# A change to a kernel

A Trainium2 kernel in raw Bass. Each change is traced through the code before it is run; then its result is given, and at the end why.

## The inputs

From the reference program:

~~~python
kernel_name = 'mk_vit_tower_postln_d2_tok_img256_r4_d77a67'
~~~

The reference program's inputs, by name, type and shape:

~~~text
x: float32 [8, 1, 1024, 64]
L0_tok_d_gamma_batched: float32 [1024, 1024]
L0_tok_Wq: float32 [64, 64]
L0_tok_bq: float32 [64]
L0_tok_Wk: float32 [64, 64]
L0_tok_bk: float32 [64]
L0_tok_Wv: float32 [64, 64]
L0_tok_bv: float32 [64]
L0_tok_Wo: float32 [64, 64]
L0_tok_bo: float32 [64]
L0_tok_prelu_a: float32 []
L0_attn_in_proj_w: float32 [256, 64]
L0_attn_conv_w: float32 [128, 1, 4]
L0_attn_conv_b: float32 [128]
L0_attn_sel_w: float32 [48, 128]
L0_attn_dt_w: float32 [128, 16]
L0_attn_dt_b: float32 [128]
L0_attn_A: float32 [128, 16]
L0_attn_D_param: float32 [128]
L0_attn_out_w: float32 [64, 128]
L0_ffn_gate_w: float32 [64, 16]
L0_ffn_gate_b: float32 [16]
L0_ffn_w1: float32 [16, 64, 128]
L0_ffn_w2: float32 [16, 64, 128]
L0_ffn_w3: float32 [16, 128, 64]
L1_attn_w_qkv: float32 [192, 64]
L1_attn_w_proj: float32 [64, 64]
L1_attn_b_proj: float32 [64]
L1_attn_rel_bias: float32 [127]
L1_ffn_route_id: int32 [64]
L1_ffn_Wi: float32 [128, 64]
L1_ffn_bi: float32 [128]
L1_ffn_Wr: float32 [2, 16, 128, 128]
L1_ffn_br: float32 [2, 16, 128]
L1_ffn_Ws: float32 [2, 1, 128, 128]
L1_ffn_bs: float32 [2, 1, 128]
L1_ffn_Wo: float32 [64, 128]
L1_ffn_bo: float32 [64]
~~~

## The kernel

This version passes the check below. Parts that the changes do not touch are left out, as marked.

~~~python
from contextlib import ExitStack
import numpy as np
import concourse.bass as bass
from concourse import mybir
F32 = mybir.dt.float32
BF16 = mybir.dt.bfloat16
I32 = mybir.dt.int32
ALU = mybir.AluOpType
ACT = mybir.ActivationFunctionType
AX = mybir.AxisListType
P = 128
B, T, D = 8, 1024, 64
PAIRS = B // 2
NT = T // P
CH = 512
NC = T // CH
HT = NT // NC
NCH = 256
NN = T // NCH
E = 128
NS = 16
NX = 16
HID = 128
WS, H, HD = 64, 8, 8
NW = T // WS
LAYERS = 2
FFN_UNITS = NC * NX
# ... lines 28 to 46 left out
K_SPLIT = 1
HQ = 4
NM = NW // 2
EPS = 1e-5
SUM_STEPS = 6
WCOL = HID + 1
PER = dict(
# ... lines 54 to 57 left out
    dt_read=2, dt_exp=2, dt_ln=2, dt_ready=1, dt_late=NN, mid_late=1, u_ready=1, u_late=NN,
    b_ps=2 * NS, dA_ready=2 * NS, dbu_ready=2 * NS - len(POOL_DRIVES), b_copied=len(POOL_DRIVES),
    dbu_pool=len(POOL_DRIVES), scanned=2 * NS, hc_ready=2 * NS - 1, hc_last=NC,
    c_rows=2, c_stored=16 * 2, c_loaded0=16 * 11, c_loaded1=16 * 11, c_loaded2=16 * 10,
    y_summed=2 * NS + 1, y_copied=1, gated_y=2 * NC,
    logit_ps=1, top_diff=1, top_silu=1, gates_ready=1, gatesT_ps=1, gatesT_sb=1,
# ... lines 64 to 70 stand in the diff
    r_ready=2 * NC, squared=4 * NN, var_ps=4 * NN, rstd=4 * NN, h_ready=4 * NN,
)
def build_tower(nc, i, out):
    with ExitStack() as ctx:
        def sb(name, shape, dt=F32):
            return ctx.enter_context(nc.sbuf_tensor(name, shape, dt))
        sem = {n: ctx.enter_context(nc.semaphore(n)) for n in PER}
        loaded = ctx.enter_context(nc.semaphore("loaded"))
        zeroed = ctx.enter_context(nc.semaphore("zeroed"))
# ... lines 80 to 92 left out
        act_chain = ctx.enter_context(nc.semaphore("act_chain"))
# ... lines 94 to 109 left out
        gate_bd = sb("gate_bd", [P, 2 * NX])
        w12 = sb("w12", [P, 2, NX, HID])
        to_model = sb("to_model", [P, NX + 4, D])
        w3 = to_model[:, 0:NX]
        foT, out_wT = to_model[:, NX], to_model[:, NX + 1]
        projT = to_model[:, NX + 2:NX + 4]
        out_bias = sb("out_bias", [P, 2])
# ... lines 117 to 123 stand in the diff
        pick = sb("pick", [P, 2 * NS], BF16)
        route = sb("route", [1, B * NT], I32)
        ident = consts[:, 0:P]
        centre = consts[:, P:2 * P]
        average = consts[:, 2 * P:3 * P]
        head_mask = consts[:, 3 * P:3 * P + HQ]
        order = consts[:, 3 * P + HQ:3 * P + HQ + NX]
# ... lines 131 to 134 left out
        gate_row = rows[:, 0:NX]
        rel_row = rows[:, NX:NX + WS]
# ... lines 137 to 155 left out
        table = work[:, 0:LAYERS * NX * WCOL].rearrange("p (l e c) -> p l e c", l=LAYERS, e=NX)
        wsT = scratch[:, 6, 0:LAYERS * HID].rearrange("p (l c) -> p l c", l=LAYERS)
        in_src = scratch[:, 10, 0:E]
        out_sum = scratch[:, 7, 0:(NX + 4) * D // 2].rearrange("p (a b) -> p a b", a=NX + 4)
        logits, logits2, hit, pick1, pick2, gates = [
            xc[:, k // 4, (k % 4) * 256:(k % 4 + 1) * 256].rearrange("p (g e) -> p g e", e=NX)
# ... lines 162 to 167 left out
        gates4 = sb("gates4", [P, NT, 4, 2 * NX], BF16)
        ident_bf = sb("ident_bf", [P, P], BF16)
        gates32 = gates.rearrange("p (t g) e -> p t (g e)", g=2)
        gates_left = zs[:, 1, 0:NT * 2 * NX].rearrange("p (t x) -> p t x", t=NT)
        gatesT = zs[:, 0, 0:CH].bitcast(BF16)
        vb = sb("vb", [P, NW, H // 2, 2, 2, HD + 1])
        q_sb, k_sb = scratch[:, 7], scratch[:, 8]
        rmax = sb("rmax", [P, 2, 2 * H])
        rsum = sb("rsum", [P, 2, H])
        ps = ctx.enter_context(nc.psum_tensor("ps", [P, 8, CH], F32))
# ... lines 178 to 192 left out
        kb = scratch[:, 3:7].rearrange("p a b -> p (a b)").rearrange("p (w h k) -> p w h k", w=NW, h=HQ)
        WIN = [slice(NW // NC * c, NW // NC * (c + 1)) for c in range(NC)]
        TOK = [slice(CH * c, CH * (c + 1)) for c in range(NC)]
# ... lines 196 to 225 left out
        def x_gated(j):
            return scratch[:, 2, (j % 2) * CH:(j % 2 + 1) * CH]
        def ffn_in(l, g):
            return scratch[:, 2 * l + g]
        def rest_of(g):
# ... lines 231 to 237 stand in the diff
            return norm_chunk(RES_BANK[k], c)
        def res_bias(k):
            return (None, None, out_bias[:, 0:1], out_bias[:, 1:2])[k]
        R_COUNT = (0, None, None, NC)
        def at(pair, name, n):
            return pair * PER[name] + n
# ... lines 244 to 248 left out
        def _(sp):
            sp.wait_ge(zeroed, 1)
# ... lines 251 to 255 left out
                sp.dma_start(dst, src).then_inc(mix_loaded, 16)
            sp.dma_start(xT[:, :], i["x_first"]).then_inc(sem["x_loaded"], 16)
            sp.wait_ge(zeroed, 2)
            for s in range(NT):
                sp.dma_start(decayT[:, s, :], i["decayT"][:, s, :]).then_inc(decay_loaded[s], 16)
# ... lines 261 to 267 stand in the diff
                (av_bd[0:D, 0:D], i["avT"]), (av_bd[D:P, D:P], i["avT"]),
                (projT[0:D, 0, :], i["projT"]), (projT[D:P, 1, :], i["projT"]), (route[:, :], i["route"]),
            ]:
                sp.dma_start(dst, src).then_inc(loaded, 16)
            sp.wait_ge(table_ready, LAYERS)
            sp.dma_start(table_dram, table).then_inc(sem["stored"], 16)
            def move(pair, more):
# ... lines 275 to 288 left out
                sp.wait_ge(sem["h_ready"], at(pair, "h_ready", NN))
# ... lines 290 to 292 left out
                for g in range(2):
                    for j in range(NT):
                        expert = sp.value_load(route[:, bass.ds(pair * (2 * NT) + (g * NT + j), 1)],
                                               min_val=0, max_val=NX - 1)
# ... lines 297 to 299 left out
                sp.wait_ge(sem["h_ready"], at(pair, "h_ready", 4 * NN))
# ... lines 301 to 306 left out
        def _(pool):
            pool.memset(wq_bd[:, :], 0.0)
            pool.memset(wk_bd[:, :], 0.0)
            pool.memset(wvo_bd[:, :], 0.0).then_inc(zeroed, 1)
            pool.memset(gate_bd[:, :], 0.0)
# ... lines 312 to 319 stand in the diff
            pool.wait_ge(mix_loaded, 16 * MIX_LOADS)
            for l in range(LAYERS):
                pool.tensor_tensor(wsT[:, l, :], wsT[:, l, :], ident, ALU.add).then_inc(shared_ready, 1)
            pool.wait_ge(mix_loaded, 16 * MIX_LOADS)
            pool.wait_ge(shared_ready, LAYERS)
            for l in range(LAYERS):
                t = table[:, l, :, 0:HID]
                pool.tensor_tensor(t, t, wsT[:, l, :].unsqueeze(1).to_broadcast([P, NX, HID]), ALU.add)
                t = table[:, l, :, HID]
                pool.tensor_scalar(t, t, v("bs", l), None, ALU.add).then_inc(table_ready, 1)
            pool.wait_ge(loaded, 16 * LOADS)
            pool.tensor_tensor(in_x[:, :, :], in_x[:, :, :],
                               in_src[:, :].unsqueeze(1).to_broadcast([P, LAGS, E]), ALU.mult).then_inc(conv_folded, 1)
            half = D // 2
            pool.tensor_tensor(out_sum, to_model[:, :, 0:half], to_model[:, :, half:D],
                               ALU.add).then_inc(out_centred, 1)
            for k in range(1, SUM_STEPS):
                half //= 2
                pool.wait_ge(out_centred, k)
                pool.tensor_tensor(out_sum[:, :, 0:half], out_sum[:, :, 0:half], out_sum[:, :, half:2 * half],
                                   ALU.add).then_inc(out_centred, 1)
            pool.wait_ge(out_centred, SUM_STEPS)
            pool.tensor_scalar(out_sum[:, :, 0], out_sum[:, :, 0], 1.0 / D, 1.0, ALU.mult, ALU.mult)\
                .then_inc(out_centred, 1)
            pool.wait_ge(out_centred, SUM_STEPS + 1)
            pool.tensor_tensor(to_model[:, :, :], to_model[:, :, :],
                               out_sum[:, :, 0:1].to_broadcast([P, NX + 4, D]),
                               ALU.subtract).then_inc(out_centred, 1)
            for pair in range(PAIRS):
                for k in range(2 * NS - 1):
                    if k in U_LATE:
                        c = U_LATE.index(k)
                        cols = slice(c * NCH, (c + 1) * NCH)
                        pool.wait_ge(sem["dt_late"], at(pair, "dt_late", c + 1))
                        pool.tensor_tensor(u[:, 1, cols], dt[:, 1, cols], xc[:, 1, cols],
                                           ALU.mult).then_inc(sem["u_late"], 1)
# ... lines 356 to 359 left out
                    pool.tensor_tensor(hc_slot(k), hs_slot(k), c_slot(k), ALU.mult).then_inc(sem["hc_ready"], 1)
                    if k + 4 in POOL_DRIVES:
                        j = k + 4
                        pool.wait_ge(sem["u_ready"], at(pair, "u_ready", 1))
                        if j >= NS:
                            pool.wait_ge(sem["u_late"], at(pair, "u_late", NN))
                        n_ = POOL_DRIVES.index(j) + 1
                        pool.wait_ge(sem["b_copied"], at(pair, "b_copied", n_))
                        pool.tensor_tensor(b_sb, u[:, j // NS, :], b_sb, ALU.mult).then_inc(sem["dbu_pool"], 1)
                for m in range(NM):
                    pool.wait_ge(sem["row_max"], at(pair, "row_max", m + 1))
                    if m >= 2:
                        pool.wait_ge(sem["att_exp"], at(pair, "att_exp", m - 1))
                    pool.tensor_tensor(
                        att_shift(m).rearrange("p (a b) -> p a b", b=WS),
# ... lines 375 to 380 stand in the diff
            pe.matmul(ps[0:D, 4, 0:D], wvT[:, :], wo_tok[:, :], start=True, stop=True)
            pe.matmul(ps[D:P, 4, 0:D], wvT[:, :], wo_tok[:, :], start=True, stop=True)
            pe.matmul(ps[:, 5, 0:D], v("bv")[0:D].to_broadcast([D, P]), wo_tok[:, :], start=True, stop=True)
            pe.matmul(ps[:, 6, 0:2], centre, vec[:, VEC["b_proj"]:VEC["b_proj"] + 2], start=True, stop=True)
            pe.matmul(ps[:, 7, 0:E], sel_dt[:, :], dt_wT[:, :], start=True, stop=True).then_inc(fold_ps, 1)
            for pair in range(PAIRS):
                mm = pe.matmul
                def norm(k, chunks=range(NN)):
                    for c in chunks:
                        pe.wait_ge(sem["squared"], at(pair, "squared", NN * k + c + 1))
                        mm(ps[:, VAR_BANKS[k][c], 0:NCH], average, sq[:, c * NCH:(c + 1) * NCH], start=True, stop=True)\
                            .then_inc(sem["var_ps"], 1)
                pe.wait_ge(sem["x_loaded"], at(pair, "x_loaded", 16))
                for c in range(NC):
                    mm(ps[:, c, :], wq_bd[:, :], xT[:, c * CH:(c + 1) * CH], start=True, stop=True)\
                        .then_inc(sem["q_ps"], 1)
                pe.wait_ge(pair_done, pair + 1)
                for c in range(NC):
                    mm(ps[:, 2 + c, :], wk_bd[:, :], xT[:, c * CH:(c + 1) * CH], start=True, stop=True)\
                        .then_inc(sem["k_ps"], 1)
                pe.wait_ge(fold_sb, 1)
                for t in range(NT):
                    m = mm(ps[:, 6 + t // 4, (t % 4) * P:(t % 4 + 1) * P], xT[:, t * P:(t + 1) * P], wvo_bd[:, :],
# ... lines 404 to 406 left out
                def scores(n):
# ... lines 408 to 414 left out
                    for g in range(2):
                        half = slice(D * g, D * g + D)
                        m = mm(ps[:, UNIT_BANK[n % 3] + g, :], k_tok[half, s * P:(s + 1) * P],
                               q_tok[half, c * CH:(c + 1) * CH], start=True, stop=True)
# ... lines 419 to 421 left out
                for n in range(UNITS):
# ... lines 423 to 427 left out
                    for g in range(2):
                        half = slice(D * g, D * g + D)
                        m = mm(ps[half, 4 + c, :], vw[:, s, half], scratch[:, n % 4, g * CH:(g + 1) * CH],
# ... lines 431 to 435 left out
                for c in range(NC):
                    pe.wait_ge(sem["h0_ready"], at(pair, "h0_ready", c + 1))
                    for lag in range(LAGS):
                        for g in range(2):
                            half = slice(D * g, D * g + D)
                            m = mm(ps[:, 2 * g + c, :], in_x[half, lag, :],
                                   padded_even[half, PAD + c * CH - lag:PAD + c * CH - lag + CH],
                                   start=(lag == 0), stop=(lag == LAGS - 1))
                    m.then_inc(sem["xin_ps"], 1)
                    for g in range(2):
                        half = slice(D * g, D * g + D)
                        m = mm(ps[:, 4 + 2 * g + c, :], in_z[half, :], h[0][half, c * CH:(c + 1) * CH],
                               start=True, stop=True)
                    m.then_inc(sem["z_ps"], 1)
                for g in range(2):
# ... lines 451 to 453 left out
                    for c in range(NC):
                        m = mm(ps[:, SEL_BANK[g] + c, :], selT[:, :], xc[:, g, c * CH:(c + 1) * CH], start=True, stop=True)
                    m.then_inc(sem["sel_ps"], 1)
                    for c in range(NC):
                        m = mm(ps[:, DT_BANK[g] + c, :], w_dt[:, :], xc[:, g, c * CH:(c + 1) * CH],
                               start=True, stop=True)
                    m.then_inc(sem["dt_ps"], 1)
                def spread_b(i):
# ... lines 462 to 471 left out
                    for c in range(NC):
                        m = mm(ps[:, c, :], pick[:, n:n + 1].to_broadcast([P, P]),
                               bc[:, g, c * CH:(c + 1) * CH], start=True, stop=True)
                    m.then_inc(sem["b_ps"], 1)
                def sum_states(k):
# ... lines 477 to 484 left out
                    if n in SKIP_AT:
                        pe.wait_ge(skip_ready, 1)
                        c = SKIP_AT.index(n)
                        mm(ps[:, 6 + c, :], skip[:, :], xc[:, g, c * CH:(c + 1) * CH], start=False, stop=False)
                    for c in range(NC):
# ... lines 490 to 493 left out
                        m = mm(ps[:, 6 + c, :], ident, hc_slot(k)[:, c * CH:(c + 1) * CH],
# ... lines 495 to 499 left out
                for k in range(2 * NS + LAG):
# ... lines 501 to 505 left out
                    if k == 2 * NS:
                        pe.wait_ge(sem["dbu_ready"], at(pair, "dbu_ready", PER["dbu_ready"]))
                        for c in range(NC):
                            mm(ps[:, c, :], centre, h[0][:, c * CH:(c + 1) * CH], start=True, stop=True)
# ... lines 510 to 513 left out
                for c in range(NC):
                    mm(ps[0:D, c, :], out_wT, u[:, 0, c * CH:(c + 1) * CH], start=False, stop=True,
                       skip_group_check=True)
                for c in range(NC):
                    pe.wait_ge(sem["gated_y"], at(pair, "gated_y", NC + 1 + c))
                    mm(ps[D:P, c, :], out_wT, u[:, 1, c * CH:(c + 1) * CH], start=False, stop=True,
                       skip_group_check=True).then_inc(sem["r_ready"], 1)
                norm(0)
                for t in range(NT):
                    pe.wait_ge(sem["h_ready"], at(pair, "h_ready", t * P // NCH + 1))
                    m = mm(ps[:, 6, t * 2 * NX:(t + 1) * 2 * NX], h[1][:, t * P:(t + 1) * P], gate_bd[:, :],
                           start=True, stop=True)
                m.then_inc(sem["logit_ps"], 1)
                def first(j):
                    c, e = divmod(j, NX)
# ... lines 529 to 532 left out
                    for g in range(2):
                        half = slice(D * g, D * g + D)
                        m = mm(ps[:, first_bank(j) + g, :], w12[half, 0, e, :], h[1][half, c * CH:(c + 1) * CH], start=True, stop=True)
                    m.then_inc(sem["h1_ps"], 1)
                def second(j):
                    e = j % NX
# ... lines 539 to 543 left out
                    for g in range(2):
                        half = slice(D * g, D * g + D)
                        m = mm(ps[:, 2 + g, :], w12[half, 1, e, :], x_gated(j)[half], start=True, stop=True)
                    m.then_inc(sem["h2_ps"], 1)
                def expert_out(j):
                    c, e = divmod(j, NX)
                    pe.wait_ge(sem["hidden"], at(pair, "hidden", j + 1))
                    for g in range(2):
                        m = mm(ps[D * g:D * g + D, 4 + c, :], w3[:, e, :], hidden_slot(j)[:, g, :],
                               start=False, stop=True, skip_group_check=True)
                    m.then_inc(sem["expert_ps"], 1)
                def spread_gate(j):
                    c, e = divmod(j, NX)
                    if j >= 2:
                        pe.wait_ge(sem["x_gated"], at(pair, "x_gated", j - 1))
                    for g in range(2):
                        r = g * NX + e
                        m = mm(ps[D * g:D * g + D, 6 + j % 2, :], pick[:, r:r + 1].to_broadcast([P, D]),
                               gatesT[:, c * CH:(c + 1) * CH], start=True, stop=True)
                    m.then_inc(sem["gate_ps"], 1)
                by_parity = av_bd[:, :].rearrange("p (c a d) -> p c a d", a=2, d=HD)
                def att_inputs(c):
                    pe.wait_ge(sem["h_ready"], at(pair, "h_ready", NN + NN // NC * (c + 1)))
                    mm(ps[:, K_BANK[c], :], ak_bd[:, :], h[2][:, TOK[c]], start=True, stop=True).then_inc(sem["ak_ps"], 1)
                    mm(ps[:, Q_BANK[c], :], aq_bd[:, :], h[2][:, TOK[c]], start=True, stop=True).then_inc(sem["aq_ps"], 1)
                    for w in range(NW // NC * c, NW // NC * (c + 1)):
                        for a in range(2):
                            m = mm(ps[D * a:D * a + D, 4 + c, (w % 8) * D:(w % 8 + 1) * D],
                                   h[2][:, w * WS:(w + 1) * WS], by_parity[:, :, a, :], start=True, stop=True)
                    m.then_inc(sem["av_ps"], 1)
                for c in range(NC):
                    mm(ps[:, 4 + c, :], ident, h[1][:, c * CH:(c + 1) * CH], start=True, stop=True)
# ... lines 576 to 578 left out
                for t in range(NT):
                    m = mm(ps[:, 6 + t // 4, (t % 4) * P:(t % 4 + 1) * P],
# ... lines 581 to 585 left out
                for j in range(FFN_UNITS + 1):
# ... lines 587 to 590 left out
                    if j == NORM_EARLY:
                        norm(1, range(NN // NC))
# ... lines 593 to 595 left out
                        spread_gate(j + 2)
                    if j == ATT_EARLY:
                        att_inputs(0)
                norm(1, range(NN // NC, NN))
                def att_scores(m_):
# ... lines 601 to 607 stand in the diff
                        w = 2 * m_ + ww
                        for g in range(2):
                            for hg in range(2):
                                r = slice(D * g + D // 2 * hg, D * g + D // 2 * (hg + 1))
                                last = mm(ps[D * g:D * g + D, hg, ww * HQ * WS:(ww + 1) * HQ * WS],
                                          q_sb[r, w * WS:(w + 1) * WS], kb[r, w].rearrange("p h k -> p (h k)"),
                                          start=True, stop=True)
                    last.then_inc(sem["att_ps"], 1)
                def att_turn(m_):
                    if m_ == 0:
                        pe.wait_ge(sem["k_blocks"], at(pair, "k_blocks", K_SPLIT * NC))
                        pe.wait_ge(sem["q_scaled"], at(pair, "q_scaled", NC))
                    pe.wait_ge(sem["att_exp"], at(pair, "att_exp", m_ + 1))
                    if m_:
                        pe.wait_ge(sem["probT_sb"], at(pair, "probT_sb", m_))
                    for b in range(2 * HQ):
                        last = pe.transpose(ps[:, 2 + b // HQ, (b % HQ) * P:(b % HQ + 1) * P],
                                            att_prob(m_)[:, b * P:(b + 1) * P], ident)
# ... lines 626 to 633 stand in the diff
                        o = ps[:, 4 + m_ % 2, ww * 144:(ww + 1) * 144].rearrange("p (g hp r) -> p g hp r", g=2, hp=H // 2)
                        for hp in range(H // 2):
                            b = hp // 2 * HQ + ww * 2 + hp % 2
                            last = mm(o[:, :, hp, :], att_probT(m_)[:, b * P:(b + 1) * P],
                                      vb[:, 2 * m_ + ww, hp].rearrange("p g a b -> p g (a b)"), start=True, stop=True)
# ... lines 639 to 642 left out
                def att_proj(m_):
                    pe.wait_ge(sem["outT_sb"], at(pair, "outT_sb", m_ + 1))
                    for ww in range(2):
                        col = (2 * m_ + ww) * WS
                        for g in range(2):
                            m = mm(ps[D * g:D * g + D, 6 + col // CH, col % CH:col % CH + WS], projT[:, ww, :],
                                   att_outT(m_)[:, g * WS:(g + 1) * WS], start=False, stop=True,
                                   skip_group_check=True)
                    m.then_inc(sem["proj_ps"], 1)
                att_scores(0)
                att_inputs(1)
                for s in range(1, NM + 5):
                    if s < NM:
                        att_scores(s)
                    if s == 1:
                        for c in range(NC):
                            mm(ps[:, 6 + c, :], ident, h[2][:, TOK[c]], start=True, stop=True)
                    if 0 <= s - 2 < NM:
                        att_turn(s - 2)
                    if 0 <= s - 3 < NM:
                        att_values(s - 3)
                    if 0 <= s - 4 < NM:
# ... lines 665 to 676 stand in the diff
                        for g in range(2):
                            name = ("f0_first", "f0_second", "l0_first", "l0_second")[2 * l + g]
                            pe.wait_ge(sem[name], at(pair, name, c + 1))
                            base = (4 if l == 0 else 0) + 2 * g
                            for t in range(c * HT, (c + 1) * HT):
                                m = mm(ps[:, base + c, (t % HT) * P:(t % HT + 1) * P], w_ring[:, l, g, t, 0:HID],
                                       ffn_in(l, g)[:, t * P:(t + 1) * P], start=True, stop=True)
                            m.then_inc(sem["l0_ps" if l == 0 else "l1_ps"], 1)
                for c in range(NC):
                    mm(ps[:, 4 + c, :], ident, h[3][:, c * CH:(c + 1) * CH], start=True, stop=True)
                for c in range(NC):
                    pe.wait_ge(sem["l1_first"], at(pair, "l1_first", c + 1))
                    pe.wait_ge(sem["l1_second"], at(pair, "l1_second", c + 1))
                    for g in range(2):
                        m = mm(ps[D * g:D * g + D, 4 + c, :], foT, ffn_in(2, g)[:, c * CH:(c + 1) * CH],
                               start=False, stop=True, skip_group_check=True)
                    m.then_inc(sem["r_ready"], 1)
                norm(3)
        @block.scalar
        def _(act):
# ... lines 697 to 704 left out
            act.activation(wvo_bd[0:D, 0:D], ps[0:D, 4, 0:D], ACT.Copy)
            act.activation(wvo_bd[D:P, D:P], ps[D:P, 4, 0:D], ACT.Copy)
            for g in range(2):
                act.activation(vo_row[:, g * D:(g + 1) * D], ps[:, 5, 0:D], ACT.Copy)
            act.activation(out_bias[:, :], ps[:, 6, 0:2], ACT.Copy)
            act.activation(w_dt[:, :], ps[:, 7, 0:E], ACT.Copy).then_inc(fold_sb, 1)
            for pair in range(PAIRS):
# ... lines 712 to 727 stand in the diff
                            act.wait_ge(sem["var_ps"], at(pair, "var_ps", NN * k + c + 1))
                            act.activation(rs[:, c * NCH:(c + 1) * NCH], ps[:, VAR_BANKS[k][c], 0:NCH], ACT.Ln,
                                           bias=v("eps")).then_inc(act_chain, 1)
                        if c > chunks.start:
                            cols = slice((c - 1) * NCH, c * NCH)
# ... lines 733 to 738 stand in the diff
                       .then_inc(sem["q_sb"], 1)
                for c in range(NC):
                    act.wait_ge(sem["retained"], at(pair, "retained", NT * (c + 1)))
                    act.activation(y_pos[:, c * CH:(c + 1) * CH], ps[:, 4 + c, :], ACT.Relu,
                                   bias=v("bo_tok")).then_inc(sem["y_pos"], 1)
                for c in range(NC):
                    cols = slice(c * CH, (c + 1) * CH)
# ... lines 746 to 753 left out
                def first_parts(g):
                    act.wait_ge(sem["sel_ps"], at(pair, "sel_ps", g + 1))
                    act.activation(bc[:, g, :], banks(SEL_BANK[g]), ACT.Copy).then_inc(sem["sel_hi"], 1)
# ... lines 757 to 776 left out
                def copy_b(j):
# ... lines 778 to 783 left out
                    act.activation(b_sb, banks(0), ACT.Copy).then_inc(sem["b_copied"], 1)
# ... lines 785 to 793 left out
                act.activation(c_rows(1), banks(SEL_BANK[1])[0:32], ACT.Copy).then_inc(sem["c_rows"], 1)
                decay(1)
                act.wait_ge(sem["sel_read"], at(pair, "sel_read", 2))
                act.activation(bc[D:P, 1, :], rest_of(1)[D:P], ACT.Copy).then_inc(sem["mid_late"], 1)
                for k in range(2, 2 * NS):
# ... lines 799 to 803 left out
                    if k == NS + 2:
                        act.wait_ge(sem["y_summed"], at(pair, "y_summed", NS))
                        act.wait_ge(sem["c_stored"], at(pair, "c_stored", 32))
                        act.activation(y_sum, banks(6), ACT.Copy).then_inc(sem["y_copied"], 1)
                    if k + 2 in POOL_DRIVES:
                        copy_b(k + 2)
                norm(0)
                for j in range(FFN_UNITS):
# ... lines 812 to 818 left out
                    if j == LEAD - 1:
                        act.wait_ge(sem["gatesT_ps"], at(pair, "gatesT_ps", 1))
                        act.activation(gatesT, banks(6), ACT.Copy).then_inc(sem["gatesT_sb"], 1)
                act.preload_act_table_set("natural_log_exp_and_others")
                norm(1, range(NN // NC))
                def att_inputs(c):
                    if c == 0:
                        act.wait_ge(sem["hidden"], at(pair, "hidden", ATT_EARLY))
                    act.wait_ge(sem["ak_ps"], at(pair, "ak_ps", c + 1))
                    act.activation(k_sb[:, TOK[c]], ps[:, K_BANK[c], :], ACT.Copy).then_inc(sem["k_copied"], 1)
                    for hh in range(K_SPLIT):
                        act.activation(kb[:, WIN[c], hh, :], ps[:, K_BANK[c], :].rearrange("p (a b) -> p a b", b=WS),
                                       ACT.Copy, scale=head_mask[:, hh:hh + 1]).then_inc(sem["k_blocks"], 1)
# ... lines 832 to 847 stand in the diff
                        if s >= 2:
                            act.wait_ge(sem["probT_ps"], at(pair, "probT_ps", s - 1))
                        act.activation(att_prob(s), att_shift(s), ACT.Exp).then_inc(sem["att_exp"], 1)
                    if 0 <= s - 1 < NM:
                        m_ = s - 1
# ... lines 853 to 855 left out
                        act.activation(att_probT(m_), banks(2), ACT.Copy).then_inc(sem["probT_sb"], 1)
                    if 0 <= s - 3 < NM:
                        m_ = s - 3
                        act.wait_ge(sem["outT_ps"], at(pair, "outT_ps", m_ + 1))
                        if m_ >= 2:
# ... lines 861 to 867 stand in the diff
                       .then_inc(sem["f0_first"], 1)
                for l in range(LAYERS):
                    name = "l0_ps" if l == 0 else "l1_ps"
                    for c in range(NC):
                        act.wait_ge(sem[name], at(pair, name, 2 * c + 1))
                        for t in range(c * HT, (c + 1) * HT):
                            m = act.activation(ffn_in(l + 1, 0)[:, t * P:(t + 1) * P],
                                               ps[:, (4 if l == 0 else 0) + c, (t % HT) * P:(t % HT + 1) * P],
                                               ACT.Relu, bias=w_ring[:, l, 0, t, HID:HID + 1])
                        m.then_inc(sem["l0_first" if l == 0 else "l1_first"], 1)
                norm(3)
                assert count[0] == per, count[0]
        @block.vector
        def _(dve):
            dve.wait_ge(padded, 1)
            for a in range(2):
                dve.memset(vb[D * a:D * a + D, :, :, :, a, HD:HD + 1], 1.0)
# ... lines 885 to 888 left out
            dve.tensor_scalar(skip[:, :], ident, v("D"), None, ALU.mult).then_inc(skip_ready, 1)
            for pair in range(PAIRS):
# ... lines 891 to 893 left out
                def norm(k, chunks=range(NN)):
                    for c in chunks:
                        cols = slice(c * NCH, (c + 1) * NCH)
                        r = res_chunk(k, c)
                        dve.wait_ge(sem["rstd"], at(pair, "rstd", NN * k + c + 1))
                        if k >= 2:
                            dve.scalar_tensor_tensor(out=h[k + 1][:, cols], in0=r, scalar=res_bias(k), in1=rs[:, cols],
                                                     op0=ALU.add, op1=ALU.mult).then_inc(sem["h_ready"], 1)
                        else:
                            dve.tensor_tensor(h[k + 1][:, cols], r, rs[:, cols], ALU.mult)\
                               .then_inc(sem["h_ready"], 1)
                for c in range(NC):
                    dve.wait_ge(sem["k_ps"], at(pair, "k_ps", c + 1))
                    dve.tensor_scalar(k_tok[:, c * CH:(c + 1) * CH], ps[:, 2 + c, :], v("bk"), None,
# ... lines 908 to 913 left out
                def shrink(c):
                    cols = slice(c * CH, (c + 1) * CH)
# ... lines 916 to 921 left out
                    dve.scalar_tensor_tensor(out=h[0][:, cols], in0=y_neg[:, cols], scalar=v("prelu"),
                                             in1=y_pos[:, cols], op0=ALU.mult, op1=ALU.add)\
                       .then_inc(sem["h0_ready"], 1)
                for n in range(UNITS):
# ... lines 926 to 933 left out
                    dve.tensor_tensor(scratch[:, n % 4].rearrange("p (g t) -> p g t", g=2), ps[:, b:b + 2, :],
                                      decayT[:, s, c * CH:(c + 1) * CH].unsqueeze(1).to_broadcast([P, 2, CH]),
                                      ALU.mult).then_inc(sem["masked"], 1)
# ... lines 937 to 952 left out
                split_low(0, slice(0, T))
# ... lines 954 to 956 left out
                dve.tensor_tensor(u[:, 0, :], dt[:, 0, :], xc[:, 0, :], ALU.mult).then_inc(sem["u_ready"], 1)
                dve.wait_ge(sem["u_ready"], at(pair, "u_ready", 1))
                def drive(k):
# ... lines 960 to 964 left out
                    if k == NS:
                        dve.wait_ge(sem["u_late"], at(pair, "u_late", NN))
                    dve.tensor_tensor(dbu_slot(k), u[:, k // NS, :], banks(0), ALU.mult)\
                       .then_inc(sem["dbu_ready"], 1)
                def scan(k):
# ... lines 970 to 976 left out
                    dve.tensor_tensor_scan(hs_slot(k), banks(dA_bank(k)), dbu_slot(k), 0.0,
                                           ALU.mult, ALU.add).then_inc(sem["scanned"], 1)
# ... lines 979 to 982 left out
                for k in range(1, 2 * NS):
# ... lines 984 to 986 left out
                    if k in LOW_LATE:
                        c = LOW_LATE.index(k)
                        dve.wait_ge(sem["mid_late"], at(pair, "mid_late", 1))
                        split_low(1, slice(c * CH, (c + 1) * CH))
                    if k in DT_LATE:
                        c = DT_LATE.index(k)
                        cols = slice(c * NCH, (c + 1) * NCH)
# ... lines 994 to 996 left out
                    if k in Y_GATED:
                        c = Y_GATED.index(k)
                        cols = slice(c * CH, (c + 1) * CH)
                        dve.wait_ge(sem["y_copied"], at(pair, "y_copied", 1))
                        dve.tensor_tensor(u[:, 0, cols], y_sum[:, cols], zs[:, 0, cols], ALU.mult)\
# ... lines 1002 to 1006 left out
                for c in range(NC):
                    cols = slice(c * CH, (c + 1) * CH)
                    dve.tensor_tensor(hc_slot(last)[:, cols], hs_slot(last)[:, cols], c_slot(last)[:, cols],
                                      ALU.mult).then_inc(sem["hc_last"], 1)
                for c in range(NC):
                    cols = slice(c * CH, (c + 1) * CH)
                    dve.wait_ge(sem["y_summed"], at(pair, "y_summed", 2 * NS + c))
                    dve.tensor_tensor(u[:, 1, cols], ps[:, 6 + c, :], zs[:, 1, cols], ALU.mult)\
                       .then_inc(sem["gated_y"], 1)
                norm(0)
                def multiply(j):
                    dve.wait_ge(sem["silu_ready"], at(pair, "silu_ready", j + 1))
                    dve.wait_ge(sem["h2_ps"], at(pair, "h2_ps", j + 1))
                    if j >= 2:
                        dve.wait_ge(sem["expert_ps"], at(pair, "expert_ps", j - 1))
                    dve.tensor_tensor(hidden_slot(j), silu_slot(j), ps[:, 2:4, :], ALU.mult).then_inc(sem["hidden"], 1)
                def gate(j):
                    c = j // NX
# ... lines 1025 to 1027 left out
                    dve.tensor_tensor(x_gated(j), h[1][:, c * CH:(c + 1) * CH], ps[:, 6 + j % 2, :],
                                      ALU.mult).then_inc(sem["x_gated"], 1)
                dve.wait_ge(sem["logit_ps"], at(pair, "logit_ps", 1))
                G = NT * 2
                def wide(t):
                    return t[:, :].unsqueeze(2).to_broadcast([P, G, NX])
                order_b = order.unsqueeze(1).to_broadcast([P, G, NX])
                then(dve.tensor_tensor(logits[:, :, :], ps[:, 6, 0:G * NX].rearrange("p (a b) -> p a b", a=G),
                                       gate_row.unsqueeze(1).to_broadcast([P, G, NX]), ALU.add))
                then(dve.tensor_reduce(m1[:, :], logits[:, :, :], AX.X, ALU.max))
                then(dve.tensor_tensor(hit[:, :, :], logits[:, :, :], wide(m1), ALU.is_equal))
                then(dve.tensor_tensor(hit[:, :, :], hit[:, :, :], order_b, ALU.mult))
                then(dve.tensor_reduce(mo[:, :], hit[:, :, :], AX.X, ALU.max))
                then(dve.tensor_tensor(pick1[:, :, :], order_b, wide(mo), ALU.is_equal))
                then(dve.scalar_tensor_tensor(out=logits2[:, :, :], in0=pick1[:, :, :], scalar=-3.0e38,
                                              in1=logits[:, :, :], op0=ALU.mult, op1=ALU.add))
# ... lines 1044 to 1047 left out
                then(dve.tensor_tensor(hit[:, :, :], hit[:, :, :], order_b, ALU.mult))
# ... lines 1049 to 1052 left out
                then(dve.tensor_tensor(g2[:, :], g2[:, :], g1[:, :], ALU.mult))
                then(dve.tensor_scalar(g1[:, :], g2[:, :], -1.0, 1.0, ALU.mult, ALU.add))
                then(dve.tensor_tensor(pick1[:, :, :], pick1[:, :, :], wide(g1), ALU.mult))
                then(dve.tensor_tensor(pick2[:, :, :], pick2[:, :, :], wide(g2), ALU.mult))
# ... lines 1057 to 1064 left out
                for j in range(FFN_UNITS):
# ... lines 1066 to 1068 left out
                    if j == NORM_EARLY:
                        norm(1, range(NN // NC))
                def k_blocks(c):
                    dve.wait_ge(sem["k_copied"], at(pair, "k_copied", c + 1))
                    for hh in range(K_SPLIT, HQ):
                        dve.tensor_scalar(kb[:, WIN[c], hh, :],
                                          k_sb[:, TOK[c]].rearrange("p (a b) -> p a b", b=WS),
                                          head_mask[:, hh:hh + 1], None, ALU.mult).then_inc(sem["k_blocks_dve"], 1)
                def bias_max(m_):
                    dve.wait_ge(sem["att_ps"], at(pair, "att_ps", m_ + 1))
                    if m_ >= 2:
                        dve.wait_ge(sem["shifted"], at(pair, "shifted", m_ - 1))
                    t1 = att_bias(m_).rearrange("p (a b) -> p a b", b=WS)
                    dve.tensor_tensor(t1, banks(0).rearrange("p (a b) -> p a b", b=WS),
                                      rel_row.unsqueeze(1).to_broadcast([P, 2 * H, WS]), ALU.add)\
                       .then_inc(sem["biased"], 1)
                    dve.wait_ge(sem["biased"], at(pair, "biased", m_ + 1))
                    dve.tensor_reduce(rmax[:, m_ % 2, :], t1, AX.X, ALU.max).then_inc(sem["row_max"], 1)
# ... lines 1087 to 1100 stand in the diff
                        dve.wait_ge(sem["normed"], at(pair, "normed", 2 * m_))
                    if m_ >= 2:
                        dve.wait_ge(sem["outT_ps"], at(pair, "outT_ps", m_ - 1))
                    o = ps[:, 4 + m_ % 2, 0:288].rearrange("p (w g h d) -> p w g h d", w=2, g=2, h=H)
                    for g in range(2):
                        half = slice(D * g, D * g + D)
                        m = dve.reciprocal(rsum[half, :, :], o[half, :, g, :, HD])
                        if g:
                            then(m)
                    for g in range(2):
                        half = slice(D * g, D * g + D)
                        dve.tensor_tensor(att_out(m_)[half].rearrange("p (w h d) -> p w h d", w=2, h=H),
                                          o[half, :, g, :, 0:HD],
                                          rsum[half, :, :].unsqueeze(3).to_broadcast([D, 2, H, HD]), ALU.mult)\
                           .then_inc(sem["normed"], 1)
                for s in range(1, NM + 3):
                    if s < NM:
# ... lines 1118 to 1120 left out
                norm(2)
                for c in range(NC):
                    dve.wait_ge(sem["f_in_ps"], at(pair, "f_in_ps", 2 * c + 2))
                    dve.tensor_scalar(ffn_in(0, 1)[:, c * CH:(c + 1) * CH], ps[:, 2 + c, :], v("bi"), 0.0,
                                      ALU.add, ALU.max).then_inc(sem["f0_second"], 1)
                for l in range(LAYERS):
                    name = "l0_ps" if l == 0 else "l1_ps"
                    for c in range(NC):
                        dve.wait_ge(sem[name], at(pair, name, 2 * c + 2))
                        for t in range(c * HT, (c + 1) * HT):
                            m = dve.tensor_scalar(ffn_in(l + 1, 1)[:, t * P:(t + 1) * P],
                                                  ps[:, (6 if l == 0 else 2) + c, (t % HT) * P:(t % HT + 1) * P],
                                                  w_ring[:, l, 1, t, HID:HID + 1], 0.0, ALU.add, ALU.max)
                        m.then_inc(sem["l0_second" if l == 0 else "l1_second"], 1)
                norm(3)
# ... lines 1136 to 1141 left out
def kernel(**a):
# ... lines 1143 to 1152 left out
    vecs = dict(
# ... lines 1154 to 1157 left out
        bs=a["L1_ffn_bs"].reshape(LAYERS, HID).T, eps=_np.full((P, 1), EPS, f32), one=_np.ones((P, 1), f32),
# ... lines 1159 to 1163 left out
    windows = _np.lib.stride_tricks.sliding_window_view(a["L1_attn_rel_bias"], WS)[::-1]
    rows = _np.concatenate([
        _np.broadcast_to(a["L0_ffn_gate_b"], (P, NX)),
        _np.concatenate([windows, windows])], axis=1)
    part = _np.arange(P)
    same = (part[:, None] // D == part[None, :] // D).astype(f32)
    head = (part[:, None] % (HQ * HD) // HD == _np.arange(HQ)[None, :]).astype(f32)
    consts = _np.concatenate([
        _np.eye(P, dtype=f32), _np.eye(P, dtype=f32) - same / D, same / D, head,
        _np.broadcast_to(NX - _np.arange(NX, dtype=f32), (P, NX))], axis=1)
# ... lines 1174 to 1184 left out
    arrays = dict(
# ... lines 1186 to 1194 left out
        aqT=qkv[0:D].T, akT=qkv[D:2 * D].T, avT=qkv[2 * D:3 * D].T, projT=a["L1_attn_w_proj"].T,
        fiT=a["L1_ffn_Wi"].T, foT=a["L1_ffn_Wo"].T, wsT=a["L1_ffn_Ws"].reshape(LAYERS, HID, HID).transpose(2, 0, 1),
# ... lines 1197 to 1211 left out
~~~

## The check

Each version is built for the chip and then run in the instruction-level simulator with its race detector on. The run must end, and the outputs must be finite and agree with the reference within bounds. A version can fail by a data race, a semaphore race, a deadlock, NaN or inf, wrong values, a read of memory that it has not written, or a refusal by the build. The simulator fills memory that was never written with NaN and refuses most reads of bytes that still belong to an earlier tile.

## Change 1, to the kernel above

~~~diff
--- before.py
+++ after.py
@@ -64,7 +64,7 @@
     h1_ps=FFN_UNITS, silu_ready=FFN_UNITS, gate_ps=FFN_UNITS, x_gated=FFN_UNITS, h2_ps=FFN_UNITS, hidden=FFN_UNITS,
     expert_ps=FFN_UNITS,
     aq_ps=NC, ak_ps=NC, av_ps=NC, k_copied=NC, q_scaled=NC, k_blocks=NC * K_SPLIT,
-    k_blocks_dve=NC * (HQ - K_SPLIT), v_blocks=4, v_blocks_dve=4, att_ps=NM, biased=NM, row_max=NM, shifted=NM, att_exp=NM,
+    k_blocks_dve=HQ - K_SPLIT, k_blocks_pool=HQ - K_SPLIT, v_blocks=4 * NC, att_ps=NM, biased=NM, row_max=NM, shifted=NM, att_exp=NM,
     probT_ps=NM, probT_sb=NM, pv_ps=NM, normed=NW, outT_ps=NM, outT_sb=NM, proj_ps=NM,
     f_in_ps=2 * NC, f0_first=NC, f0_second=NC, l0_ps=2 * NC, l1_ps=2 * NC, l0_first=NC, l0_second=NC,
     l1_first=NC, l1_second=NC,
@@ -117,7 +117,7 @@
         aq_bd = sb("aq_bd", [P, P])
         ak_bd = sb("ak_bd", [P, P])
         av_bd = sb("av_bd", [P, P])
-        fiT = sb("fiT", [P, 2, HID])
+        fiT = sb("fiT", [P, HID])
         c_dram = nc.dram_tensor("c_rows", (2, NS, T), F32, kind="Internal").ap()
         table_dram = nc.dram_tensor("routed_table", (P, LAYERS, NX, WCOL), F32, kind="Internal").ap()
         consts = sb("consts", [P, i["consts"].shape[1]])
@@ -231,7 +231,7 @@
             return scratch[:, 6] if g == 0 else y_sum
         SEL_BANK, DT_BANK = (0, 6), (2, 4)
         RES_BANK = (0, 4, 6, 4)
-        VAR_BANKS = ((2, 3, 4, 5), (0, 1, 6, 7), (0, 1, 2, 3), (6, 7, 2, 3))
+        VAR_BANKS = ((2, 3, 4, 5), (0, 1, 6, 7), (0, 1, 4, 5), (6, 7, 2, 3))
         def norm_chunk(bank, c):
             return banks(bank)[:, c * NCH:(c + 1) * NCH]
         def res_chunk(k, c):
@@ -261,7 +261,7 @@
             for dst, src in [
                 (in_src[0:D, :], i["in_xT"]), (in_src[D:P, :], i["in_xT"]), (in_x[:, :, :], i["taps"]), (in_z[0:D, :], i["in_zT"]), (in_z[D:P, :], i["in_zT"]), (selT[:, :], i["selT"]),
                 (pick[:, :], i["pick"]), (out_wT, i["out_wT"]), (w3, i["w3"]),
-                (foT, i["foT"]), (fiT[0:D, 0, :], i["fiT"]), (fiT[D:P, 1, :], i["fiT"]),
+                (foT, i["foT"]), (fiT[0:D, :], i["fiT"]), (fiT[D:P, :], i["fiT"]),
                 (gate_bd[0:D, 0:NX], i["gate_w"]), (gate_bd[D:P, NX:2 * NX], i["gate_w"]),
                 (aq_bd[0:D, 0:D], i["aqT"]), (aq_bd[D:P, D:P], i["aqT"]),
                 (ak_bd[0:D, 0:D], i["akT"]), (ak_bd[D:P, D:P], i["akT"]),
@@ -312,8 +312,7 @@
             pool.memset(aq_bd[:, :], 0.0)
             pool.memset(ak_bd[:, :], 0.0)
             pool.memset(av_bd[:, :], 0.0)
-            pool.memset(projT, 0.0)
-            pool.memset(fiT[:, :, :], 0.0).then_inc(zeroed, 1)
+            pool.memset(projT, 0.0).then_inc(zeroed, 1)
             pool.memset(vb[:, :, :, :, :, :], 0.0)
             pool.memset(padded_even[:, 0:PAD], 0.0).then_inc(padded, 1)
             pool.wait_ge(table_loaded, 16 * 2)
@@ -375,6 +374,13 @@
                         att_bias(m).rearrange("p (a b) -> p a b", b=WS),
                         rmax[:, m % 2, :].unsqueeze(2).to_broadcast([P, 2 * H, WS]),
                         ALU.subtract).then_inc(sem["shifted"], 1)
+                    if m == 1:
+                        pool.wait_ge(sem["k_copied"], at(pair, "k_copied", NC))
+                        for hh in range(K_SPLIT, HQ):
+                            pool.tensor_scalar(kb[:, WIN[1], hh, :],
+                                               k_sb[:, TOK[1]].rearrange("p (a b) -> p a b", b=WS),
+                                               head_mask[:, hh:hh + 1], None, ALU.mult)\
+                                .then_inc(sem["k_blocks_pool"], 1)
         @block.tensor
         def _(pe):
             pe.wait_ge(mix_loaded, 16 * MIX_LOADS)
@@ -601,7 +607,9 @@
                     c = 2 * m_ // (NW // NC)
                     pe.wait_ge(sem["q_scaled"], at(pair, "q_scaled", c + 1))
                     pe.wait_ge(sem["k_blocks"], at(pair, "k_blocks", K_SPLIT * (c + 1)))
-                    pe.wait_ge(sem["k_blocks_dve"], at(pair, "k_blocks_dve", (HQ - K_SPLIT) * (c + 1)))
+                    pe.wait_ge(sem["k_blocks_dve"], at(pair, "k_blocks_dve", HQ - K_SPLIT))
+                    if c:
+                        pe.wait_ge(sem["k_blocks_pool"], at(pair, "k_blocks_pool", HQ - K_SPLIT))
                     if m_:
                         pe.wait_ge(sem["biased"], at(pair, "biased", m_))
                     for ww in range(2):
@@ -626,8 +634,7 @@
                     last.then_inc(sem["probT_ps"], 1)
                 def att_values(m_):
                     pe.wait_ge(sem["probT_sb"], at(pair, "probT_sb", m_ + 1))
-                    pe.wait_ge(sem["v_blocks"], at(pair, "v_blocks", 4))
-                    pe.wait_ge(sem["v_blocks_dve"], at(pair, "v_blocks_dve", 4))
+                    pe.wait_ge(sem["v_blocks"], at(pair, "v_blocks", 4 * NC if m_ else 4))
                     if m_ >= 2:
                         pe.wait_ge(sem["outT_sb"], at(pair, "outT_sb", m_ - 1))
                     for ww in range(2):
@@ -665,12 +672,17 @@
                         att_out_turn(s - 4)
                     if 0 <= s - 5 < NM:
                         att_proj(s - 5)
-                norm(2)
+                    if s == NM + 1:
+                        pe.wait_ge(sem["biased"], at(pair, "biased", NM))
+                        norm(2, range(NN // NC))
                 for c in range(NC):
                     pe.wait_ge(sem["h_ready"], at(pair, "h_ready", 2 * NN + NN // NC * (c + 1)))
                     for g in range(2):
-                        mm(ps[:, 2 * g + c, :], fiT[:, g, :], h[3][:, c * CH:(c + 1) * CH],
+                        half = slice(D * g, D * g + D)
+                        mm(ps[:, 2 * g + c, :], fiT[half, :], h[3][half, c * CH:(c + 1) * CH],
                            start=True, stop=True).then_inc(sem["f_in_ps"], 1)
+                    if c == 0:
+                        norm(2, range(NN // NC, NN))
                 pe.wait_ge(sem["w_routed"], at(pair, "w_routed", PER["w_routed"]))
                 for l in range(LAYERS):
                     for c in range(NC):
@@ -712,16 +724,18 @@
                 count[0] = 0
                 def then(ins):
                     link(act, act_chain, per, pair, count, ins)
-                def norm(k, chunks=range(NN)):
+                def squares(k, chunks):
                     for c in chunks:
+                        part = c // (NN // NC)
                         if k == 1:
-                            act.wait_ge(sem["expert_ps"], at(pair, "expert_ps", NX * (c // (NN // NC) + 1)))
+                            act.wait_ge(sem["expert_ps"], at(pair, "expert_ps", NX * (part + 1)))
                         elif k == 2:
-                            act.wait_ge(sem["proj_ps"], at(pair, "proj_ps", NM))
+                            act.wait_ge(sem["proj_ps"], at(pair, "proj_ps", NM // NC * (part + 1)))
                         else:
-                            act.wait_ge(sem["r_ready"], at(pair, "r_ready", R_COUNT[k] + c // (NN // NC) + 1))
+                            act.wait_ge(sem["r_ready"], at(pair, "r_ready", R_COUNT[k] + part + 1))
                         act.activation(sq[:, c * NCH:(c + 1) * NCH], res_chunk(k, c), ACT.Square,
                                        bias=res_bias(k) if k >= 2 else 0.0).then_inc(sem["squared"], 1)
+                def roots(k, chunks):
                     before = count[0]
                     for c in range(chunks.start, chunks.stop + 1):
                         if c < chunks.stop:
@@ -733,6 +747,9 @@
                             act.wait_ge(act_chain, pair * per + before + c - chunks.start)
                             act.activation(rs[:, cols], rs[:, cols], ACT.Exp, scale=-0.5).then_inc(sem["rstd"], 1)
                     count[0] += len(chunks)
+                def norm(k, chunks=range(NN)):
+                    squares(k, chunks)
+                    roots(k, chunks)
                 for c in range(NC):
                     act.wait_ge(sem["q_ps"], at(pair, "q_ps", c + 1))
                     act.activation(q_tok[:, c * CH:(c + 1) * CH], ps[:, c, :], ACT.Identity, bias=v("bq"))\
@@ -832,16 +849,19 @@
                     act.wait_ge(sem["aq_ps"], at(pair, "aq_ps", c + 1))
                     act.activation(q_sb[:, TOK[c]], ps[:, Q_BANK[c], :], ACT.Copy, scale=float(HD) ** -0.5)\
                        .then_inc(sem["q_scaled"], 1)
+                def v_blocks(c):
+                    act.wait_ge(sem["av_ps"], at(pair, "av_ps", c + 1))
+                    av = ps[:, 4 + c, :].rearrange("p (w g hp d) -> p w g hp d", w=NW // NC, g=2, hp=H // 2)
+                    for a in range(2):
+                        half = slice(D * a, D * a + D)
+                        for g in range(2):
+                            act.activation(vb[half, WIN[c], :, g, a, 0:HD], av[half, :, g, :, :], ACT.Copy)\
+                               .then_inc(sem["v_blocks"], 1)
                 att_inputs(0)
-                act.wait_ge(sem["av_ps"], at(pair, "av_ps", 1))
-                av = ps[:, 4, :].rearrange("p (w g hp d) -> p w g hp d", w=NW // NC, g=2, hp=H // 2)
-                for a in range(2):
-                    half = slice(D * a, D * a + D)
-                    for g in range(2):
-                        act.activation(vb[half, WIN[0], :, g, a, 0:HD], av[half, :, g, :, :], ACT.Copy)\
-                           .then_inc(sem["v_blocks"], 1)
+                v_blocks(0)
                 norm(1, range(NN // NC, NN))
                 att_inputs(1)
+                v_blocks(1)
                 for s in range(NM + 4):
                     if s < NM:
                         act.wait_ge(sem["shifted"], at(pair, "shifted", s + 1))
@@ -861,7 +881,11 @@
                             act.wait_ge(sem["proj_ps"], at(pair, "proj_ps", m_ - 1))
                         act.activation(att_outT(m_), ps[:, 4 + m_ % 2, 3 * P:4 * P], ACT.Copy)\
                            .then_inc(sem["outT_sb"], 1)
-                norm(2)
+                    if s == NM:
+                        squares(2, range(NN // NC))
+                    if s == NM + 1:
+                        roots(2, range(NN // NC))
+                norm(2, range(NN // NC, NN))
                 for c in range(NC):
                     act.wait_ge(sem["f_in_ps"], at(pair, "f_in_ps", 2 * c + 1))
                     act.activation(ffn_in(0, 0)[:, c * CH:(c + 1) * CH], ps[:, c, :], ACT.Relu, bias=v("bi"))\
@@ -1087,14 +1111,6 @@
                 k_blocks(0)
                 norm(1, range(NN // NC, NN))
                 bias_max(0)
-                k_blocks(1)
-                dve.wait_ge(sem["av_ps"], at(pair, "av_ps", NC))
-                av = ps[:, 5, :].rearrange("p (w g hp d) -> p w g hp d", w=NW // NC, g=2, hp=H // 2)
-                for a in range(2):
-                    half = slice(D * a, D * a + D)
-                    for g in range(2):
-                        dve.tensor_copy(vb[half, WIN[1], :, g, a, 0:HD], av[half, :, g, :, :])\
-                           .then_inc(sem["v_blocks_dve"], 1)
                 def att_norm(m_):
                     dve.wait_ge(sem["pv_ps"], at(pair, "pv_ps", m_ + 1))
                     if m_:
~~~

### Trace

1. Hunks in order.
   - PER: `k_blocks_dve` 6→3, new `k_blocks_pool` 3, `v_blocks` 8, `v_blocks_dve` gone.
   - `fiT` shrinks to `[P, HID]`.
   - `VAR_BANKS[2]` becomes (0,1,4,5).
   - SP fills the two halves of `fiT`.
   - Pool drops the `fiT` memset; `zeroed` moves to `projT`.
   - Pool writes `kb[:, WIN[1], 1:4]` after shift m=1.
   - PE `att_scores` waits on the new counts; `att_values` waits on `v_blocks` 4 or 8.
   - PE norm(2) is split; the `fiT` matmuls contract 64 rows.
   - ACT splits norm into `squares` and `roots`.
   - ACT gains `v_blocks(1)` and runs half of norm(2) inside the loop.
   - DVE loses `k_blocks(1)` and its `vb` copies.

2. Constants: NW=16, NM=8, NC=2, NN=4, K_SPLIT=1, HQ=4. Pool issues hh=1,2,3, so 3 increments per pair. DVE keeps `k_blocks(0)`, also 3. `v_blocks` has 2·2 per call and two calls, 8. Each count equals its PER entry, so `at(pair, ...)` stays aligned in later pairs.

3. `fiT`. Are unwritten bytes read once the memset is gone? The loads write partitions 0–63 and 64–127, all HID columns, and the matmuls read exactly `fiT[half, :]`. The number of list entries is unchanged, so `loaded` still totals the same. `zeroed` 2 sits on the last memset guarding the block-diagonal buffers that SP waits for. The old zero half contributed nothing, so K=64 yields the same sum. Group g=0 goes to bank c and g=1 to bank 2+c. The Trainium skill's PSUM page forbids different row tiles from sharing a bank at once; these are different banks. Its TensorE page says matmuls finish in program order, so `f_in_ps` 2c+1 and 2c+2 mean g=0 and g=1. Closed.

4. Pool's `kb` write. Operands are `k_sb`, `head_mask` and `kb`, all SBUF. `k_sb[TOK[1]]` is written by ACT, and `k_copied` NC covers it. Does the write overtake an earlier user of scratch 3..6? ACT's second copy follows `ak_ps` 2, and PE issues that only after the FFN loop, norm(1) and `att_scores(0)`; PE has by then consumed `hidden` for every unit. The readers are `att_scores(4..7)`, where c = 2·4//8 = 1, and they wait for `k_blocks_pool` 3. Scores 0..3 read windows 0–7 only, and Pool writes 8–15. ACT writes hh=0, a different element set.

5. Does Pool close a cycle? At m=1 it has `row_max` 2, which needs only `att_scores(1)`, and `k_copied` 2 precedes ACT's loop. PE stops at score 4 at worst, after Pool's needs were issued. No cycle. `k_sb` now lives into the attention loop; whether an attention buffer overlaps scratch 8 is set in omitted lines. The same omission covers `sq` and `rs` at their new time. Nothing printed shows such an overlap.

6. `v_blocks(1)` reads bank 5 on ACT after `av_ps` 2. `att_values(0)` writes bank 4 after `v_blocks` 4, when the four bank-4 copies are complete. `att_values(1)` writes bank 5 after 8, when all bank-5 reads are complete. Windows 8–15 are first used at m=4. The ones column at HD is DVE's and disjoint from `0:HD`. ACT's block needs only PE's `att_inputs(1)`, which precedes any need for ACT's loop.

7. Waits removed with the DVE block: `k_copied` 2 and `av_ps` 2. DVE's next PSUM read is `bias_max(1)`, guarded by `att_ps` 2, and `att_scores(1)` follows `att_inputs(1)` on PE. `att_norm` waits for `pv_ps`. No remaining printed DVE access loses its producer.

8. First half of norm(2) on ACT. At s=8 `squares` waits for `proj_ps` 4. `att_proj` m=0..3 writes columns 0..511, bank 6; m=4..7 writes bank 7. Chunks 0 and 1 of `banks(6)` are bank 6, so values are final and PE writes another bank.

9. Cycle test around s=8 and 9. ACT at s=8 needs `probT_ps` 8, `outT_ps` 6 and `proj_ps` 4. PE at s=9 issues `att_turn(7)`, `att_values(6)`, `att_out_turn(5)` and `att_proj(4)` before its norm. These need `att_exp` 8, `probT_sb` 7 and `outT_sb` 5, all from ACT s=7, besides DVE's normalisation. ACT then passes s=8 and produces `squared` 9 and 10, which release PE. ACT at s=9 first takes `outT_ps` 7, from PE's s=10, after PE's norm has issued; then `roots` takes `var_ps` 9 and 10. It closes without a loop.

10. PSUM for that half: variance goes to banks 0 and 1. `biased` NM=8 says DVE finished its last read of the scores. The next writer of bank 0 is `fiT` c=0, behind `h_ready` 10, hence `rstd` 10, hence both Ln reads. Its other target, bank 2, was last read by the copy counted in `probT_sb` 8, already waited on in `att_values(7)`.

11. Second half: PE issues norm chunks 2,3 after `fiT` c=0, into banks 4 and 5. The last users there are pv and outT of m=6 and m=7. DVE's reads finished before `att_out_turn` could use `att_out`; ACT's reads are counted by `outT_sb` 8, waited on in `att_proj(7)`. ACT's squares need `proj_ps` 8. DVE runs norm(2) chunks 0,1 from `rstd` 10, giving `h_ready` 10 to PE, then receives 11 and 12. No cycle. The first layer writes banks 4 and 6 after `f0_first` and `f0_second`, behind the Ln reads on ACT and the residual reads on DVE.

12. `act_chain`: `roots` takes `before` from `count[0]` and adds 2 per call. The halves add 4 as the former call did, and squares add none, so the final `count[0] == per` holds. For a half, the Exp of its first chunk waits for `before + 1`, the Ln just issued; the last trip waits for `before + 2`. `squared` and `rstd` keep ascending order 9..12.

13. Forecast: no printed line yields a fault. The riskiest new access is the variance matmul into banks 0 and 1 during attention, closed by `pe.wait_ge(sem["biased"], at(pair, "biased", NM))`. The residual doubt is the omitted placement of `sq`, `rs` and the attention buffers, whose lifetimes now overlap differently. A pass is expected.

Verdict before the run: it passes the check (chance of passing: 77 in 100).

### Result

The version passed the check. It also gave the right result on a Trainium2 chip.

## Why change 1 passed

A near version failed with a data race:

~~~text
PsumBankConflict: PSUM bank conflict (core 0): Activation READ(ps) and the earlier PE WRITE(ps) both use PSUM bank 5, partitions 0-31, and nothing orders them: the earlier instruction is PE instruction #805 and engine Activation is only synchronized with PE instructions through #804.
Prior Instruction I-3700 :  PE Matmult wait:S[squared]>=12 out=[dt.float32@ps_set+2560:[[4096, 128], [1, 256]]] in=[dt.float32@work_set+1792:[[4128, 128], [1, 256]], dt.float32@consts_set+256:[[404, 128], [1, 128]]] start_tensor_calc=True stop_tensor_calc=True tile_size=(128, 128) tile_position=(0, 0)  update:S[var_ps]++1
[cut]
~~~

From that version to this one:

~~~diff
--- before.py
+++ after.py
@@ -232,5 +232,5 @@
         SEL_BANK, DT_BANK = (0, 6), (2, 4)
         RES_BANK = (0, 4, 6, 4)
-        VAR_BANKS = ((2, 3, 4, 5), (0, 1, 6, 7), (0, 1, 5, 5), (6, 7, 2, 3))
+        VAR_BANKS = ((2, 3, 4, 5), (0, 1, 6, 7), (0, 1, 4, 5), (6, 7, 2, 3))
         def norm_chunk(bank, c):
             return banks(bank)[:, c * NCH:(c + 1) * NCH]
~~~

The easiest place to break is the second half of norm(2). ACT's `squares` finishes chunks 2 and 3 before `roots` starts, so `squared` 12 can already release PE's chunk 3 variance matmul while ACT's Ln reads chunk 2. That Ln waits only for `var_ps` 11. Nothing orders the two, so they need different banks.

`VAR_BANKS[2]` as `(0, 1, 4, 5)` gives chunk 2 bank 4 and chunk 3 bank 5. The near version's `(0, 1, 5, 5)` put both in bank 5. Its message names the pair's earlier side: I-3700 waits `S[squared]>=12`, chunk 3's matmul, and writes `ps_set+2560`, which is bank 5 (5 × 512). The other side is an Activation read of `ps` ordered only through PE #804, likely the Ln of chunk 2 after `var_ps` 11.

The rule is in the message and the Trainium skill's PSUM page: two engines may not use one bank and quadrant together, whatever the columns. The passing kernel had four distinct banks, `(0, 1, 2, 3)`. Banks 0 and 1 separate the first half in the same way, and `biased` NM keeps that half behind DVE's score reads.

The trace in hindsight. Steps 9 to 11 decided it, closing the cycles and the earlier users of banks 0, 1, 4 and 5. They never tested chunk 2's Ln against chunk 3's matmul, the pair the near version broke.

Step 11 is false in "The first layer writes banks 4 and 6": over both c it writes banks 4, 5, 6 and 7. Step 12 is false in "waits for `before + 1`, the Ln just issued": `before + 1` is the first chunk's Ln, issued one trip earlier; the one just issued is `before + 2`. Its "adds 2 per call" holds for the half calls only: `count[0] += len(chunks)` adds 4 in `norm(0)` and `norm(3)`.

Step 5's doubt about where `sq`, `rs` and the attention buffers lie rested on left-out lines; the detector's pass and the chip's right result settle it for these runs.

To carry over. When a normalisation is split so that all squares precede the roots, check that each chunk's PSUM result has a bank that no later chunk's matmul of the same call writes, since ACT's read and PE's later writes are then unordered unless a wait orders them.
